# A change to a kernel

A Trainium2 kernel in raw Bass. Each change is traced through the code before it is run; then its result is given, and at the end why.

## The inputs

The reference program's inputs, by name, type and shape:

~~~text
L0_attn_x: float32 [4, 256, 256]
L0_attn_q_kernel: float32 [16, 256, 128]
L0_attn_kv_kernel: float32 [2, 8, 256, 128]
L0_attn_out_kernel: float32 [16, 128, 256]
L0_attn_q_norm_scale: float32 [128]
L0_attn_k_norm_scale: float32 [128]
L0_ffn_w_gate: float32 [256, 1024]
L0_ffn_w_up: float32 [256, 1024]
L0_ffn_w_down: float32 [1024, 256]
L1_attn_W_K: float32 [16, 128, 256]
L1_attn_W_Q: float32 [16, 128, 256]
L1_attn_W_V: float32 [16, 128, 256]
L1_attn_W_O: float32 [256, 2048]
L1_ffn_W1: float32 [1024, 256]
L1_ffn_W2: float32 [256, 1024]
L1_ffn_W3: float32 [1024, 256]
~~~

## The kernel

This version passes the check below. Parts that the changes do not touch are left out, as marked.

~~~python
from contextlib import ExitStack
import concourse.bass as bass
# ... lines 3 to 8 stand in the diff
P = 128
D = 256
NC = D // P
TOK = 1024
TILES = TOK // P
DH = 128
# ... lines 15 to 19 left out
ATTN_SCALE = 0.08838834764831845
# ... lines 21 to 23 left out
WA = (1024, 1536)
WA_FFN = 2048
WB = 512
WB_FFN = 1024
FIRST_SLOT, LOOP_FROM, LOOP_STEP, LOOPS, LAST_SLOT = -5, 11, 16, 3, 70
FIRST_TAIL = UNITS - 8 + 7
TAIL_SLOT = UNITS - 4
# ... lines 31 to 36 stand in the diff
    return it is not None or 0 <= c < UNITS
def need(eng, sem, it, c, per=1):
    if it is not None:
        eng.wait_ge(sem, it * (LOOP_STEP * per) + max(c, 1))
    elif c > 0:
        eng.wait_ge(sem, c)
def need_pairs(eng, sem, it, c, per_pair):
    if it is not None:
        eng.wait_ge(sem, it * (2 * per_pair) + c)
    elif c > 0:
        eng.wait_ge(sem, c)
def in_parts(L, it, m):
    return it is not None or FIRST_SPLIT[L] <= m < SPLIT_VALUES
def build(nc, x_in, wa, wax, wb, wdown0, w2t, consts, scales, out):
    with ExitStack() as ctx:
        def sb(name, shape, dt=F32):
            return ctx.enter_context(nc.sbuf_tensor(name, shape, dt))
        def sem(name):
            return ctx.enter_context(nc.semaphore(name))
        bank = [ctx.enter_context(nc.psum_tensor(f"bank{i}", [P, 512], F32)) for i in range(8)]
        S_BANK, PJ_BANK, TQ_BANK, PT_BANK, O_BANK, OP_BANK = 0, 2, 4, 5, 6, 7
# ... lines 58 to 61 left out
        a_w = [[sb(f"a_{part}{s}", [P, WA_FFN], F32R) for part in ("hi", "lo")] for s in range(2)]
        b_w = [[sb(f"b_{part}{s}", [P, WB_FFN], F32R) for part in ("hi", "lo")] for s in range(2)]
        with ExitStack() as whole:
# ... lines 65 to 69 left out
            v = sb1("v", [P, 2, TILES, 2 * DH])
# ... lines 71 to 84 left out
        def q_part(part, hh):
            return q_parts[:, 2 * hh + part, :]
        def k_part(part, hh, half):
            return ((k_gate[:, 0, :], k_gate[:, 1, :]), (k_last[:, 0, :], k_last[:, 1, :]),
                    (k_raw0[:, :], k_raw1[:, :]), (k_v[:, 0, :], k_v[:, 1, :]))[2 * hh + part][half]
        def v_plain(L, slot, t):
            return v[:, slot, t // 2 if L == 1 and slot == 0 else t, :]
        enc = [sb("enc_hi", [P, 2, TOK], F32R), sb("enc_lo", [P, 2, TOK], F32R)]
# ... lines 93 to 98 stand in the diff
        sumsq = sb("sumsq", [P, 2, 3])
        meansq = sb("meansq", [P, 2, 3])
        rms_r = sb("rms_r", [P, TILES, 3])
        cst = sb("cst", [P, 1536])
        scl = sb("scl", [P, 4, DH])
# ... lines 104 to 106 left out
        sin_c = cst[:, 512:768].rearrange("p (i d) -> p i d", i=2)
# ... lines 108 to 129 left out
        with ExitStack() as first_layer:
# ... lines 131 to 134 left out
            cos_t = sb0("cos_t", [P, 2, 3, DH])
            sin_t = sb0("sin_t", [P, 2, 3, DH])
        v_early = sb("v_early", [P, 2, 2, 512], F32R)
        turned = [turned0, sb("turned1", [P, 2, 2, 256], F32R)]
        def v_part(L, part, slot, e):
            if L == 0:
                return b_w[slot][part][:, WB + e * DH:WB + (e + 1) * DH]
            if e < 2:
# ... lines 143 to 149 stand in the diff
        s_sin, s_cos, s_second = (sem(n) for n in ("sin_made", "cos_made", "second_head_tables"))
        ln = {n: sem("ln_" + n) for n in ("stats", "mv", "ve", "r", "xn", "turned", "hi", "lo")}
        names = ("scores", "max", "exp", "rinv", "pt", "ptev", "pv", "ehi", "elo", "op", "opadd0", "opadd",
                 "proj", "vproj", "qkev", "vev", "sq", "ms", "rp", "rot", "radd", "roped", "tq", "tqev",
                 "a0hi", "a0", "ahi", "a", "bhi", "b", "ptlo", "vlo", "qklo")
        at = [{n: sem(f"L{L}_{n}") for n in names} for L in range(2)]
        raw_as = [[sem(f"L{L}_raw_a{s}") for s in range(2)] for L in range(2)]
        raw_bs = [[sem(f"L{L}_raw_b{s}") for s in range(2)] for L in range(2)]
        fnames = ("whi", "w", "gate", "up", "silu", "h", "abs", "cmp", "hs", "hi", "lo", "whi2", "w2", "down", "xadd")
# ... lines 159 to 164 stand in the diff
            late = [[(f"x{s}", s, main + c, c) for c in range(0, rest, 512)] for s in range(2)]
            first = [("a9", 1, c, c) for c in range(0, main, 512)]
            ps = first + late[1] if f == 0 else late[0] + late[1] + first
            if f == 1:
# ... lines 169 to 172 left out
        def pieces_until(f, last):
            return max(i + 1 for i, p in enumerate(pieces[f]) if p[0] == last)
# ... lines 175 to 180 left out
        def ln_dve_bn(dve, st, t):
            nc.vector.bn_stats(ln_stats[:, t % 4, :], x[:, t, :]).then_inc(ln["stats"], 1)
        def ln_dve_aggr(dve, st, t):
            dve.wait_ge(ln["stats"], 8 * st + t + 1)
            nc.vector.bn_aggr(ln_mv[:, t, :], ln_stats[:, t % 4, :]).then_inc(ln["mv"], 1)
        def ln_dve_ve(dve, st, t):
            dve.wait_ge(ln["mv"], 8 * st + t + 1)
            nc.vector.tensor_scalar(ln_ve[:, t:t + 1], ln_mv[:, t, 1:2], LN_EPS, None, ALU.add).then_inc(ln["ve"], 1)
        def ln_dve_stats(dve, st, *tiles):
            for step in (ln_dve_bn, ln_dve_aggr, ln_dve_ve):
# ... lines 191 to 199 stand in the diff
        def ln_pool_two(pool, st, t):
            pool.wait_ge(ln["ve"], 8 * st + t + 2)
            nc.gpsimd.tensor_tensor(ln_r[:, t:t + 2], ln_ve[:, t:t + 2], neg_half[:, 0:2], ALU.pow).then_inc(ln["r"], 2)
        def ln_pool(pool, st, t):
            i = 8 * st + t
            pool.wait_ge(ln["ve"], i + 1)
            nc.gpsimd.tensor_tensor(ln_r[:, t:t + 1], ln_ve[:, t:t + 1], neg_half[:, 0:1], ALU.pow).then_inc(ln["r"], 1)
        def ln_dve_scale(dve, st, t):
            i = 8 * st + t
            dve.wait_ge(ln["r"], i + 1)
            if i >= 4:
                dve.wait_ge(ln["turned"], i - 3)
            nc.vector.tensor_scalar(xn[:, t % 4, :], x[:, t, :], ln_mv[:, t, 0:1], ln_r[:, t:t + 1],
                                    ALU.subtract, ALU.mult).then_inc(ln["xn"], 1)
        def ln_pe(pe, st, t, bk):
            i = 8 * st + t
            pe.wait_ge(ln["xn"], i + 1)
            for c in range(NC):
                mm = pe.transpose(bank[bk][:, c * P:(c + 1) * P], xn[:, t % 4, c * P:(c + 1) * P], ident)
            mm.then_inc(ln["turned"], 1)
        def ln_act(act, st, t, bk):
            i = 8 * st + t
            act.wait_ge(ln["turned"], i + 1)
            src = bank[bk][:, 0:D].rearrange("p (c t) -> p c t", c=NC)
            nc.scalar.copy(xT[0][:, :, t * P:(t + 1) * P], src).then_inc(ln["hi"], 1)
        def ln_dve_lo(dve, st, t, bk):
            i = 8 * st + t
            dve.wait_ge(ln["hi"], i + 1)
            src = bank[bk][:, 0:D].rearrange("p (c t) -> p c t", c=NC)
            nc.vector.tensor_tensor(xT[1][:, :, t * P:(t + 1) * P], src, xT[0][:, :, t * P:(t + 1) * P].bitcast(F32),
                                    ALU.subtract).then_inc(ln["lo"], 1)
# ... lines 231 to 234 left out
        def pe_scores1(pe, it, c, b, hh):
            s, ps = at[1], bank[S_BANK + c % 2]
            q, k, ts = 2 * hh, 2 * hh + 1, slice(b * P, (b + 1) * P)
            pe.matmul(ps[:, 0:128], qk1[:, 0, q, ts], qk1[:, 0, k, ts], start=True, stop=True)
            if it is not None or c >= SPLIT_SCORES:
                k0 = b % 2 * D
                for i, (l, r) in enumerate(PASSES):
# ... lines 242 to 246 left out
        def pe_scores(pe, L, it, c):
            s = at[L]
            if live(it, c):
# ... lines 250 to 255 left out
                else:
                    need(pe, s["qkev"], it, c - u + 4 * (b // 2) + 2 * hh + 2)
                    if it is not None or c >= SPLIT_SCORES:
# ... lines 259 to 261 left out
                ps = bank[S_BANK + c % 2]
                t0 = b * D
                pe.matmul(ps[:, 0:128], qk[:, q, t0:t0 + 128], qk[:, k, t0:t0 + 128], start=True, stop=True)
                pe.matmul(ps[:, 128:384], qk[:, q, t0 + 128:t0 + 256], qk[:, k, t0:t0 + 256],
                          start=True, stop=True).then_inc(s["scores"], 1)
        def pe_output(pe, L, it, c):
            s = at[L]
            m = c - 6
            if live(it, m):
# ... lines 271 to 280 left out
                elif m == SECOND_OUTPUT_TQ:
# ... lines 282 to 284 left out
                elif m > SECOND_OUTPUT_FROM:
# ... lines 286 to 288 left out
                for h in range(2):
                    for i, (l, r) in enumerate(PASSES):
# ... lines 291 to 293 left out
        def pe_turn_probs(pe, L, it, c):
            s = at[L]
            m = c - 2
            if live(it, m):
                need(pe, s["exp"], it, 2 * m + 2, 2)
                need(pe, s["ptev"], it, m)
                if it is not None or m > FIRST_SPLIT[L]:
                    need(pe, s["ptlo"], it, (m if it is not None else min(m, SPLIT_VALUES)) - FIRST_SPLIT[L])
                for j in range(3):
                    mm = pe.transpose(bank[PT_BANK][:, j * P:(j + 1) * P], probs[:, m % 4, j * P:(j + 1) * P], ident)
                mm.then_inc(s["pt"], 1)
        def pe_values(pe, L, it, c):
            s = at[L]
            m = c - 3
            if live(it, m):
                u = m % 8
                b, hh = u // 2, u % 2
                vc = 0 if L == 0 else hh * DH
# ... lines 312 to 314 left out
                if in_parts(L, it, m):
                    need(pe, s["ptlo"], it, m + 1 - FIRST_SPLIT[L])
                    need_pairs(pe, s["vlo"], it, (m - hh + 2 - FIRST_SPLIT[L]) // 2, 4)
                    for i, (l, r) in enumerate(PASSES):
                        pe.matmul(bank[O_BANK][:, 0:256], v_part(L, l, m // 8 % 2, b)[:, vc:vc + DH], turned[L][:, r, m % 2, :],
                                  start=i == 0, stop=False, skip_group_check=True)
                else:
                    pe.matmul(bank[O_BANK][:, 0:256], v_plain(L, m // 8 % 2, 2 * b)[:, vc:vc + DH], probs_t[:, m % 2, 0:256],
                              start=True, stop=False, skip_group_check=True)
                pe.matmul(bank[O_BANK][:, 128:256], v_plain(L, m // 8 % 2, 2 * b + 1)[:, vc:vc + DH], probs_t[:, m % 2, 256:384],
                          start=False, stop=True, skip_group_check=True).then_inc(s["pv"], 1)
        def pe_turn_heads(pe, L, it, c):
            s = at[L]
            if L == 0:
                m = c + 3
                if live(it, m):
                    need(pe, s["roped"], it, m + 1)
                    need(pe, s["tqev"], it, m)
# ... lines 333 to 338 stand in the diff
                pe_turn_probs(pe, L, it, c)
                pe_output(pe, L, it, c)
                pe_values(pe, L, it, c)
                pe_scores(pe, L, it, c + 1)
                pe_turn_heads(pe, L, it, c)
                return
            if not (L == 1 and it is None and c < 2):
                pe_scores(pe, L, it, c)
            m = c + 5
            if live(it, m):
                t, slot = m % 8, (m // 8) % 2
                if t == 0:
                    if it is None and m == 0:
                        if L == 1:
                            pe.wait_ge(s["a0"], 4)
                    else:
                        need_pairs(pe, s["a"], it, 4 * (m // 8), 4)
                if it is None and m < 8 and (L == 1 or m >= 2):
                    ready = m + 1 if L == 0 else 4 * (m // 4 + 1)
                    pe.wait_ge(ln["lo"], 16 * L + ready)
                ps = bank[PJ_BANK + m % 2]
                if L == 0:
                    need(pe, s["rot"], it, m - 1)
                    if m % 2 == 0 and (it is not None or m - 2 >= FIRST_SPLIT[0]):
                        need_pairs(pe, s["vlo"], it, (m - FIRST_SPLIT[0]) // 2, 4)
                    order = [(g, p) for g in range(NC) for p in PASSES]
                    if it is None and m < 2:
# ... lines 366 to 374 stand in the diff
                else:
                    half, w = t // 4, t % 4
                    need(pe, s["qkev"], it, m - 1)
                    if it is not None or m - 2 >= SPLIT_SCORES:
                        need(pe, s["qklo"], it, m - 1 - SPLIT_SCORES)
                    for i, (g, (l, r)) in enumerate([(g, p) for g in range(NC) for p in PASSES]):
# ... lines 381 to 386 stand in the diff
                if live(it, m):
                    t, slot = m % 8, (m // 8) % 2
                    if it is None and m < 8:
                        pe.wait_ge(ln["lo"], 16 + 4 * (m // 4 + 1))
                    need(pe, s["vev"], it, m)
                    need_pairs(pe, s["vlo"], it, (m + 1) // 2, 4)
                    for i, (g, (l, r)) in enumerate([(g, p) for g in range(NC) for p in PASSES]):
# ... lines 394 to 401 left out
        def act_turned(act, L, it, m):
            s = at[L]
            if live(it, m):
                need(act, s["pt"], it, m + 1)
                need(act, s["pv"], it, m - 1)
                if in_parts(L, it, m):
                    nc.scalar.copy(turned[L][:, 0, m % 2, :], bank[PT_BANK][:, 0:256])
                    nc.scalar.copy(probs_t[:, m % 2, 256:384], bank[PT_BANK][:, 256:384]).then_inc(s["ptev"], 1)
                else:
                    nc.scalar.copy(probs_t[:, m % 2, :], bank[PT_BANK][:, 0:384]).then_inc(s["ptev"], 1)
        def act_slot(act, L, it, c):
# ... lines 413 to 416 left out
            if live(it, m):
# ... lines 418 to 421 left out
                nc.scalar.copy(enc[0][:, hh, b * D:(b + 1) * D], bank[O_BANK][:, 0:D]).then_inc(s["ehi"], 1)
            m = c + 4
            if live(it, m):
                t = m % 8
                need(act, s["proj"], it, m + 1)
                if L == 0:
                    need(act, s["ms"], it, m - 1)
                    for a in range(3):
                        nc.scalar.activation(gate[:, m % 2, a * DH:(a + 1) * DH], bank[PJ_BANK + m % 2][:, a * DH:(a + 1) * DH], ACT.Square,
                                             accum_out=sumsq[:, m % 2, a:a + 1]).then_inc(s["sq"], 1)
                    need(act, s["pv"], it, m - t % 2 - 14)
                    if t % 2 == 0 and (it is not None or m >= FIRST_SPLIT[0]):
                        nc.scalar.copy(v_part(0, 0, m // 8 % 2, t // 2), bank[PJ_BANK + m % 2][:, 384:512])
                    nc.scalar.copy(v[:, m // 8 % 2, t, 0:DH], bank[PJ_BANK + m % 2][:, 384:512]).then_inc(s["vev"], 1)
                else:
                    half, w = t // 4, t % 4
                    need(act, s["scores"], it, m - t + 4 * half - 4)
                    if it is None and m == 0:
# ... lines 440 to 442 left out
                    if it is None and m < SPLIT_SCORES:
                        nc.scalar.copy(dst, src).then_inc(s["qkev"], 1)
                    else:
                        nc.scalar.copy(dst[:, 0, :, :], src[:, 0, :, :])
                        if w % 2 == 0:
                            hi = q_part(0, w // 2)[:, half * D:(half + 1) * D].rearrange("p (b d) -> p b d", b=2)
                            nc.scalar.copy(hi, src[:, 1, :, :]).then_inc(s["qkev"], 1)
                        else:
                            nc.scalar.copy(k_part(0, w // 2, half), bank[PJ_BANK + m % 2][:, :]).then_inc(s["qkev"], 1)
                    if it is None and m == 3:
                        ln_act(act, 2, 6, LN2_BANK[6])
                        ln_act(act, 2, 7, LN2_BANK[7])
                    need(act, s["vproj"], it, m + 1)
                    need(act, s["pv"], it, m - t % 2 - 14)
                    if it is None and m == 0:
                        act.wait_ge(ff[0]["cmp"], 12)
                    elif it is None and m == 8:
                        act.wait_ge(ff[0]["down"], 12)
                    src = bank[TQ_BANK][:, 0:D]
                    if t % 2 == 0 and m // 8 % 2 == 0:
                        nc.scalar.copy(v_part(1, 0, m // 8 % 2, t // 2), src).then_inc(s["vev"], 1)
                    else:
                        if t % 2 == 0:
                            nc.scalar.copy(v_part(1, 0, m // 8 % 2, t // 2), src)
                        nc.scalar.copy(v_plain(1, m // 8 % 2, t), src).then_inc(s["vev"], 1)
# ... lines 468 to 525 left out
        def dve_maxima(dve, L, it, c):
            s = at[L]
            if live(it, c):
                b, hh = c % 8 // 2, c % 2
                for r, (c0, c1) in enumerate(((0, 128), (128, 384))):
                    scale = rms_r[:, 2 * b + r, hh:hh + 1] if L == 0 else -float(DH) ** -0.5
                    nc.vector.tensor_tensor_reduce(out=scores[:, c % 2, c0:c1], in0=bank[S_BANK + c % 2][:, c0:c1],
                                                   in1=mask[L][:, c0:c1], scale=scale, scalar=HIGH, op0=ALU.add, op1=ALU.min,
                                                   accum_out=negmax[:, c % 2, r:r + 1]).then_inc(s["max"], 1)
        def dve_slot(dve, L, it, c):
# ... lines 536 to 554 left out
            if live(it, m):
                t = m % 8
                if L == 1 and (it is not None or m >= SPLIT_SCORES):
                    need(dve, s["qkev"], it, m + 1)
                    half, w = t // 4, t % 4
                    if w % 2 == 0:
                        cs = slice(half * D, (half + 1) * D)
                        parts = [q_part(i, w // 2)[:, cs].rearrange("p (b d) -> p b d", b=2) for i in range(2)]
# ... lines 563 to 571 left out
                if L == 0:
# ... lines 573 to 575 left out
                    nc.vector.tensor_tensor(rot_a[:, m % 2, :], ps[:, 0:384],
                                            cos_t[:, t % 2, :, :].rearrange("p a d -> p (a d)"), ALU.mult)
                    need(dve, s["sq"], it, 3 * m + 3, 3)
                    need(dve, s["rp"], it, m - 1)
                    nc.vector.tensor_scalar(meansq[:, m % 2, :], sumsq[:, m % 2, :], 1.0 / DH, RMS_EPS,
                                            ALU.mult, ALU.add).then_inc(s["ms"], 1)
                    need(dve, s["radd"], it, m - 1)
                    nc.vector.tensor_tensor(
                        rot_b[:, m % 2, :].rearrange("p (a h d) -> p a h d", a=3, h=2),
                        ps[:, 0:384].rearrange("p (a h d) -> p a h d", a=3, h=2)[:, :, ::-1, :],
                        sin_t[:, t % 2, :, :].rearrange("p a (h d) -> p a h d", h=2), ALU.mult).then_inc(s["rot"], 1)
                    if t % 2 == 0 and (it is not None or m >= FIRST_SPLIT[0]):
                        nc.vector.tensor_tensor(v_part(0, 1, m // 8 % 2, t // 2), ps[:, 384:512],
                                                v_part(0, 0, m // 8 % 2, t // 2).bitcast(F32), ALU.subtract).then_inc(s["vlo"], 1)
        def split(hi, lo, src, eng, s_hi, wait, s_lo):
            nc.gpsimd.tensor_tensor(hi, src, zero[:, 0:1].broadcast_to(list(src.shape)), ALU.add).then_inc(s_hi, 1)
            wait()
            nc.gpsimd.tensor_tensor(lo, src, hi.bitcast(F32), ALU.subtract).then_inc(s_lo, 1)
        def pool_slot(pool, L, it, c):
            s = at[L]
            if L == 0:
                m = c + 3
                if live(it, m):
# ... lines 599 to 607 left out
                    nc.gpsimd.tensor_tensor(rot_a[:, m % 2, 256:384], rot_a[:, m % 2, 256:384],
                                            rms_r[:, t, 2:3].broadcast_to([P, DH]), ALU.mult).then_inc(s["roped"], 1)
            m = c + 5
            second = L == 1 and it is None and -2 <= c < 2
            if second or (it is not None or 8 <= m < 64) and m % 2 == 0:
                pair, part = (1, c + 2) if second else (m // 8 + 1, m % 8 // 2)
                w, slot = WA[L] // 4, pair % 2
# ... lines 615 to 620 stand in the diff
                        pool.wait_ge(ff[0]["up"], 16)
                cs = slice(part * w, (part + 1) * w)
                done = 4 * (pair - 1) + part + 1
# ... lines 624 to 631 stand in the diff
                    need(pool, s["op"], it, 8 * (pair - 1))
                cs = slice(part * w, (part + 1) * w)
                done = 4 * pair + part + 1
                split(b_w[slot][0][:, cs], b_w[slot][1][:, cs], raw_b[:, slot, cs], pool, s["bhi"],
                      lambda: need_pairs(pool, s["bhi"], it, done, 4), s["b"])
# ... lines 637 to 646 left out
        def pe_gate_up(pe, f, k, tiles=range(4)):
# ... lines 648 to 650 left out
            for j in tiles:
                i = 4 * k + j
                r = i % 3
                if j == 0:
                    pe.wait_ge(ln["lo"], base + 4 * (th + 1))
# ... lines 656 to 671 left out
                elif i == 0:
# ... lines 673 to 675 left out
                elif i == 1:
                    pe.wait_ge(L["rot" if f == 0 else "qkev"], UNITS)
                else:
                    pe.wait_ge(L["ptev"], UNITS)
                    pe.wait_ge(ln["lo"], base + 4)
                    if f == 0:
                        pe.wait_ge(L["opadd"], UNITS - 1)
                for up in range(2):
                    ps = bank[2 * r + up]
                    for q, (g, (l, rr)) in enumerate([(g, p) for g in range(NC) for p in PASSES]):
# ... lines 686 to 690 left out
                if i < len(turns):
                    for tile in turns[i]:
                        if tile == 4:
                            pe.wait_ge(L["elo"], UNITS)
                        elif tile == 5:
                            pe.wait_ge(L["opadd"], UNITS)
                        else:
                            pe.wait_ge(ln["lo"], base + tile - 1)
                        ln_pe(pe, 2 * f + 1, tile, 6 + tile % 2)
        def pe_gate_up_part(pe, half):
            s, cs = ff[0], slice(half * D, (half + 1) * D)
            pe.wait_ge(ln["lo"], 8 + 2 * (half + 1))
            for up in range(2):
                for q, (g, (l, rr)) in enumerate([(g, p) for g in range(NC) for p in PASSES]):
                    c0 = g * HID + up * 512
                    mm = pe.matmul(bank[up][:, cs], a_w[0][l][:, c0:c0 + P], xT[rr][:, g, cs], start=q == 0, stop=q == 5)
                if half == 1:
                    mm.then_inc(s["up" if up else "gate"], 1)
        def pe_drain0(pe):
            L = at[0]
            for t in range(4):
# ... lines 712 to 720 left out
                elif t >= 2:
                    pe.wait_ge(ln["lo"], 8 + t - 1)
# ... lines 723 to 731 left out
        def pe_down(pe, f, k, tiles=range(4)):
            s, L = ff[f], at[f]
            t = k % 2
            for tt in tiles:
                d = 4 * k + tt
                if tt == 0:
# ... lines 738 to 741 left out
                    else:
                        pe.wait_ge(s["hi"], 4 * k + 4)
                        pe.wait_ge(s["lo"], 4 * k + 4)
                        if k < 2:
                            need_pieces(pe, f, f"b{t}")
                if d < 2:
                    pe.wait_ge(ln["lo"], 16 * f + 16)
# ... lines 749 to 771 left out
        def pe_last_down1(pe):
# ... lines 773 to 775 left out
            for j in range(4):
                pe.wait_ge(s["hi"], 12 + j + 1)
                pe.wait_ge(s["lo"], 12 + j + 1)
# ... lines 779 to 819 left out
        def act_ln_gate(act, f):
            st = 2 * f + 1
# ... lines 822 to 849 left out
        def act_hi(act, k, tiles=range(4)):
# ... lines 851 to 854 left out
            for j in tiles:
                act.wait_ge(ff[1]["h"], 4 * k + j + 1)
                nc.scalar.copy(encf[0][:, j, :], hid[:, k % 2, j, :]).then_inc(ff[1]["hi"], 1)
# ... lines 858 to 901 left out
        def dve_hidden(dve, f, i):
# ... lines 903 to 910 left out
            if k >= 2 and f == 1:
                dve.wait_ge(s["hi"], 4 * k - 8 + j + 1)
                dve.wait_ge(s["lo"], 4 * k - 8 + j + 1)
            nc.vector.tensor_tensor(hidden(f, k, j), bank[2 * (i % 3) + 1][:, :], gate[:, i % 2, :],
                                    ALU.mult).then_inc(s["h"], 1)
        def dve_ln_hidden(dve, f):
            st = 2 * f + 1
# ... lines 918 to 926 left out
        def dve_drain0(dve):
# ... lines 928 to 930 left out
            def lo(t):
# ... lines 932 to 980 left out
        s_sum, s_vote = sem("beaten_sums"), sem("votes")
# ... lines 982 to 989 left out
        def dve_count(dve, k, step):
            if step == 0:
                dve.wait_ge(ff[0]["cmp"], 3 * k + 3)
                nc.vector.tensor_scalar(flags2[:, 6:8, :], flags2[:, 4:6, :], -1.0, 257.0, ALU.mult, ALU.add).then_inc(s_sum, 1)
# ... lines 994 to 999 left out
        def dve_keep(dve, k, half):
# ... lines 1001 to 1003 left out
            nc.vector.scalar_tensor_tensor(out=h, in0=votes[:, j:j + 2, :], scalar=1.5, in1=h, op0=(ALU.is_ge, ALU.is_lt)[half],
                                           op1=ALU.mult).then_inc(ff[0]["hs"], 2)
        def act_piece(act, n):
            hi, _, source = piece_views(act, 0, n)
            nc.scalar.copy(hi, source).then_inc(ff[0]["whi2"], 1)
        def dve_piece(dve, n):
            hi, lo, source = piece_views(dve, 0, n)
            dve.wait_ge(ff[0]["whi2"], n - POOL_PIECES + 1)
            nc.vector.tensor_tensor(lo, source, hi.bitcast(F32), ALU.subtract).then_inc(ff[0]["w2"], 1)
        A0 = WA[1] // 4
        def act_next_a(act):
            act.wait_ge(raw_as[1][0], 16)
            act.wait_ge(ff[0]["up"], 12)
            for part in range(4):
                cs = slice(part * A0, (part + 1) * A0)
                nc.scalar.copy(a_w[0][0][:, cs], raw_a[:, 0, cs]).then_inc(at[1]["a0hi"], 1)
        def dve_next_a(dve, *parts):
            for part in parts:
                cs = slice(part * A0, (part + 1) * A0)
                dve.wait_ge(at[1]["a0hi"], part + 1)
                nc.vector.tensor_tensor(a_w[0][1][:, cs], raw_a[:, 0, cs], a_w[0][0][:, cs].bitcast(F32),
                                        ALU.subtract).then_inc(at[1]["a0"], 1)
# ... lines 1026 to 1064 left out
        def dve_ffn1_lo(dve, k, tiles=range(4)):
            s = ff[1]
            for j in tiles:
                dve.wait_ge(s["hi"], 4 * k + j + 1)
                nc.vector.tensor_tensor(encf[1][:, j, :], hid[:, k % 2, j, :], encf[0][:, j, :].bitcast(F32),
                                        ALU.subtract).then_inc(s["lo"], 1)
# ... lines 1071 to 1087 left out
        def piece_views(eng, f, n):
# ... lines 1089 to 1095 left out
            elif what == "a9":
                eng.wait_ge(raw_as[f][1], 16 * 5)
# ... lines 1098 to 1108 left out
        def pool_piece(pool, f, n):
            hi, lo, source = piece_views(pool, f, n)
            split(hi, lo, source, pool, ff[f]["whi"], lambda: pool.wait_ge(ff[f]["whi"], n + 1), ff[f]["w"])
        def pool_piece_lo(pool, f, n):
            hi, lo, source = piece_views(pool, f, n)
            pool.wait_ge(ff[f]["whi"], n + 1)
            nc.gpsimd.tensor_tensor(lo, source, hi.bitcast(F32), ALU.subtract).then_inc(ff[f]["w"], 1)
        def late_tile(part, j):
            return part.rearrange("p (u c) -> p u c", u=2)[:, :, j * P:(j + 1) * P]
        def act_late_hi(act, j):
            act.wait_ge(s_late, 32)
            src = late_tile(hid_last[:, 0:2, :].rearrange("p j t -> p (j t)"), j)
            nc.scalar.copy(late_tile(a_w[0][0][:, HID:2 * HID], j), src).then_inc(s_late_hi, 1)
# ... lines 1122 to 1126 left out
        def act_piece_hi(act, f, n):
            hi, _, source = piece_views(act, f, n)
            nc.scalar.copy(hi, source).then_inc(ff[f]["whi"], 1)
        def pool_tail(pool, f):
            def tail(t):
                if f == 0 and t == -1:
                    pool_late_lo(pool, 0)
                if t >= 0:
                    ln_pool(pool, 2 * f + 1, t)
            return tail
        def pool_drain0(pool):
            for t in range(1, 8):
                if t < 4:
                    pool.wait_ge(ln["xn"], 8 + t)
                    pool_late_lo(pool, t)
                elif t in (5, 6):
                    pool.wait_ge(ln["xn"], 8 + t)
# ... lines 1144 to 1151 stand in the diff
                    ln_pool(nc.gpsimd, 2, t)
            if c == 5:
                nc.gpsimd.wait_ge(s_w2, 16)
                nc.gpsimd.wait_ge(ff[0]["hs"], 16)
            if 5 <= c <= 10:
# ... lines 1157 to 1163 left out
                nc.gpsimd.tensor_tensor(b[:, :, n % 2, :], a[:, :, 0, :], a[:, :, 1, :],
                                        (ALU.add, ALU.subtract)[n % 2]).then_inc(s_bf, 1)
            if 9 <= c <= 10:
                pool_piece(nc.gpsimd, 1, c - 9)
        block = ctx.enter_context(nc.Block())
# ... lines 1169 to 1176 stand in the diff
                    slot = pair % 2
                    if L == 1 and it is None and pair < 2:
                        if pair == 1:
                            need_pieces(sp, 0, "a9")
                    if it is None and pair == 2:
                        sp.wait_ge(s["a0"], 1 if L == 0 else 4)
                    else:
                        need_pairs(sp, s["a"], it, 4 * (pair - 2), 4)
                    n = pair if it is None else it * 2 + pair
                    if not (L == 0 and it is None and pair == 0):
                        sp.dma_start(raw_a[:, slot, 0:WA[L]], wa[L][n]).then_inc(raw_as[L][slot], 16)
                def load_b(it, pair):
                    slot = pair % 2
                    n = pair if it is None else it * 2 + pair
                    if L == 1 and it is None and pair < 2:
                        sp.wait_ge(ff[0]["down"], 12 + 4 * pair)
                    if it is not None or pair < PAIRS:
                        need_pairs(sp, s["b"], it, 4 * (pair - 1), 4)
                        sp.dma_start(raw_b[:, slot, 0:WB], wb[L][n]).then_inc(raw_bs[L][slot], 16)
                def load(it, pair):
                    load_a(it, pair)
                    load_b(it, pair)
# ... lines 1199 to 1206 left out
                def load_late():
                    late = (WA_FFN - WA[L]) // 512
                    for h in range(2):
                        sp.dma_start(hid_last[:, late * h:late * (h + 1), :].rearrange("p j t -> p (j t)"),
                                     wax[L][h]).then_inc(s_late, 16)
                if L == 1:
                    sp.wait_ge(ff[0]["down"], 16)
# ... lines 1214 to 1218 left out
                with sp.Fori(0, 2) as it:
                    load(it, 4)
                    load(it, 5)
                if L == 0:
                    sp.dma_start(w2_a[:, :, :].rearrange("p a d -> p (a d)"), w2t).then_inc(s_w2, 16)
                load(None, 8)
                load(None, 9)
                if L == 0:
                    for h in range(2):
                        sp.wait_ge(s["b"], 28 + 4 * h)
                        sp.dma_start(raw_b[:, h, :], wdown0[h]).then_inc(raw_bs[0][h], 16)
            o_v = out.rearrange("(t p) d -> p t d", p=P)
            sp.wait_ge(ff[1]["xadd"], 8)
            sp.dma_start(o_v[:, 0:4, :], x[:, 0:4, :]).then_inc(s_out, 16)
            for t in range(4, 8):
                sp.wait_ge(ff[1]["xadd"], 8 + t + 1)
                sp.dma_start(o_v[:, t, :], x[:, t, :]).then_inc(s_out, 16)
            sp.wait_ge(s_out, 5 * 16)
        @block.gpsimd
        def _(pool):
            nc.gpsimd.memset(zero[:, :], 0.0).then_inc(s_zero, 1)
# ... lines 1240 to 1251 stand in the diff
            pool_drain0(pool)
            for t in range(4):
                ln_pool(pool, 2, t)
            slots(pool, 1, pool_slot, pool_head, pool_tail(pool, 1))
            for n in range(2, 5):
                pool_piece_lo(pool, 1, n)
            for n in range(5, len(pieces[1])):
                if pieces[1][n][0] == "b1" and pieces[1][n - 1][0] == "b0":
                    pool.wait_ge(ff[1]["lo"], 4)
                pool_piece(pool, 1, n)
        QA = WA[0] // 4
        @block.scalar
        def _(act):
            act.dma_start(cst[:, 0:256], consts[:, 0:256]).then_inc(s_ident, 16)
            act.dma_start(raw_a[:, 0, 0:WA[0]], wa[0][0]).then_inc(raw_as[0][0], 16)
            act.dma_start(scl[:, :, :], scales).then_inc(s_scl, 16)
            act.dma_start(cst[:, 256:768], consts[:, 256:768]).then_inc(s_rope, 16)
            act.dma_start(cst[:, 768:1536], consts[:, 768:1536]).then_inc(s_mask, 16)
            act.wait_ge(raw_as[0][0], 16)
# ... lines 1271 to 1291 stand in the diff
                            ln_act(act, 2, t, LN2_BANK[t])
                def tail(t):
                    if 2 <= t < 6:
                        if t == 2:
# ... lines 1296 to 1298 left out
                        ln_act(act, 2 * L + 1, t - 2, PJ_BANK + t % 2)
# ... lines 1300 to 1302 left out
                        act_piece_hi(act, 1, t - 3)
                slots(act, L, act_slot, head, tail)
                if L == 0:
                    act_drain0(act)
# ... lines 1307 to 1330 stand in the diff
            dve.wait_ge(s_cos, 2)
            dve.wait_ge(s_second, 2)
            for L in range(2):
                def tail(t):
                    st, c = 2 * L + 1, t + FIRST_TAIL
                    if t < 0:
                        return
                    if t > 0:
# ... lines 1339 to 1341 left out
                        ln_dve_scale(dve, st, t - 1)
                    dve.wait_ge(at[L]["opadd"], UNITS - 8 + t + 1)
                    ln_dve_bn(dve, st, t)
                    if 2 <= t < 6:
                        ln_dve_lo(dve, st, t - 2, PJ_BANK + t % 2)
                    ln_dve_aggr(dve, st, t)
                    ln_dve_ve(dve, st, t)
                    if t == 1:
                        dve_rinv(dve, L, None, c)
                def head(c):
# ... lines 1352 to 1377 stand in the diff
                        dve_count(dve, 3, 1)
                        dve_keep(dve, 3, 0)
                    elif L == 1 and c == -3:
                        dve_keep(dve, 3, 1)
                    elif L == 1 and c == -2:
                        for t in range(4, 10):
                            if t < 8:
                                dve_xadd(dve, 0, 3, t - 4)
                                dve.wait_ge(ff[0]["xadd"], 8 + t + 1)
                                ln_dve_stats(dve, 2, t)
                            if 5 <= t < 9:
                                ln_dve_scale(dve, 2, t - 1)
                            if t >= 6:
                                ln_dve_lo(dve, 2, t - 2, LN2_BANK[t - 2])
                slots(dve, L, dve_slot, head, tail)
                if L == 0:
                    dve_drain0(dve)
# ... lines 1395 to 1411 stand in the diff
                        pe.wait_ge(ff[0]["xadd"], 13)
                        ln_pe(pe, 2, 4, LN2_BANK[4])
                        pe_last_down0(pe, 3)
                        pe.wait_ge(ff[0]["xadd"], 14)
                        ln_pe(pe, 2, 5, LN2_BANK[5])
                    elif L == 1 and c == -2:
                        pe.wait_ge(ln["lo"], 20)
                        ln_pe(pe, 2, 6, LN2_BANK[6])
                        pe_scores(pe, 1, None, 0)
                        pe.wait_ge(ln["lo"], 21)
                        ln_pe(pe, 2, 7, LN2_BANK[7])
                        pe.wait_ge(ff[0]["xadd"], 16)
                        pe_scores(pe, 1, None, 1)
                def tail(t):
                    if L == 1 and 1 <= t < 5:
                        pe_hadamard(pe, t - 1)
                    if 1 <= t < 5:
# ... lines 1429 to 1433 left out
                        elif t >= 3:
                            pe.wait_ge(ln["lo"], 8 * (2 * L + 1) + t - 2)
                        ln_pe(pe, 2 * L + 1, t - 1, PJ_BANK + (t - 1) % 2)
# ... lines 1437 to 1440 left out
def shape_constants(np):
# ... lines 1442 to 1452 left out
    frac = np.arange(0, DH, 2, dtype=np.float32) / np.float32(DH)
# ... lines 1454 to 1456 left out
    cos = np.concatenate([cos, cos], 1).reshape(2, P, DH).transpose(1, 0, 2).reshape(P, 2 * DH)
    sin = np.concatenate([-sin, sin], 1).reshape(2, P, DH).transpose(1, 0, 2).reshape(P, 2 * DH)
    return np.concatenate([ident, had, cos, sin, mask0, mask1], 1).astype(np.float32)
def kernel(**inputs):
# ... lines 1461 to 1478 left out
    wb0 = a["L0_attn_out_kernel"].reshape(PAIRS, 2, DH, D).transpose(0, 2, 1, 3).reshape(PAIRS, P, -1)
    wb1 = a["L1_attn_W_O"].T.reshape(PAIRS, 2, DH, D).transpose(0, 2, 1, 3).reshape(PAIRS, P, -1)
# ... lines 1481 to 1483 left out
    swap = np.roll(np.arange(DH), DH // 2)
    scales = np.broadcast_to(np.stack([sq, sk, sq[swap], sk[swap]])[None], (P, 4, DH))
# ... lines 1486 to 1497 left out
~~~

## The check

Each version is built for the chip and then run in the instruction-level simulator with its race detector on. The run must end, and the outputs must be finite and agree with the reference within bounds. A version can fail by a data race, a semaphore race, a deadlock, NaN or inf, wrong values, a read of memory that it has not written, or a refusal by the build. The simulator fills memory that was never written with NaN and refuses most reads of bytes that still belong to an earlier tile.

## Change 1, to the kernel above

~~~diff
--- before.py
+++ after.py
@@ -3,6 +3,7 @@
 from concourse import mybir
 F32 = mybir.dt.float32
 F32R = mybir.dt.float32r
+BF16 = mybir.dt.bfloat16
 U8, U16 = mybir.dt.uint8, mybir.dt.uint16
 ALU = mybir.AluOpType
 ACT = mybir.ActivationFunctionType
@@ -31,6 +32,8 @@
 SECOND_OUTPUT_FROM, SECOND_OUTPUT_TQ = UNITS - 10, UNITS - 6
 FIRST_SPLIT, SPLIT_VALUES = (8, 0), UNITS - 8
 SPLIT_SCORES = 8
+FIRST_B = (0, 1, 2, 4)
+WARM_UP = (11, 2, 3)
 HI_HI, HI_LO, LO_HI = (0, 0), (0, 1), (1, 0)
 PASSES = (HI_HI, HI_LO, LO_HI)
 def live(it, c):
@@ -93,6 +96,7 @@
         scores = sb("scores", [P, 2, 384])
         probs = sb("probs", [P, 4, 384])
         probs_t = sb("probs_t", [P, 2, 384])
+        blank = probs[:, 0, :].bitcast(BF16)
         negmax = sb("negmax", [P, 2, 2])
         rowsum = sb("rowsum", [P, 16, 2])
         rinv = sb("rinv", [P, 16, 2])
@@ -143,7 +147,7 @@
                 return v_early[:, slot, part, e * D:(e + 1) * D]
             return b_w[slot][part][:, WB + (e - 2) * D:WB + (e - 1) * D]
         w2_b = work[:, 0:8 * D].rearrange("p (a d) -> p a d", d=D)
-        s_x = [sem(f"x_loaded{i}") for i in range(4)]
+        s_x = [sem(f"x_loaded{i}") for i in range(5)]
         s_ident, s_rope, s_mask = sem("identity_loaded"), sem("rotation_loaded"), sem("masks_loaded")
         s_scl, s_w2 = sem("scales_loaded"), sem("w2_loaded")
         s_zero, s_half, s_scq = (sem(n) for n in ("zero_set", "half_set", "qscale_made"))
@@ -159,6 +163,7 @@
         ff = [{n: sem(f"F{f}_{n}") for n in fnames} for f in range(2)]
         s_late, s_late_hi, s_late_lo = (sem("late_columns_" + n) for n in ("loaded", "high", "low"))
         s_bf, s_hadmm, s_hadev = (sem(n) for n in ("butterfly", "had_product", "w2_made"))
+        s_blank = sem("blank_set")
         s_out = sem("stored")
         def ffn_pieces(f):
             rest, main = WA_FFN - WA[f], WA[f]
@@ -191,9 +196,12 @@
                 for t in tiles:
                     step(dve, st, t)
         def ln_dve_stats_two(dve, st, t):
-            for step in (ln_dve_bn, ln_dve_aggr):
-                for i in (t, t + 1):
-                    step(dve, st, i)
+            for i in (t, t + 1):
+                ln_dve_bn(dve, st, i)
+            ln_dve_aggr_two(dve, st, t)
+        def ln_dve_aggr_two(dve, st, t):
+            for i in (t, t + 1):
+                ln_dve_aggr(dve, st, i)
             dve.wait_ge(ln["mv"], 8 * st + t + 2)
             nc.vector.tensor_scalar(ln_ve[:, t:t + 2].unsqueeze(2), ln_mv[:, t:t + 2, 1:2], LN_EPS, None,
                                     ALU.add).then_inc(ln["ve"], 2)
@@ -333,6 +341,9 @@
                     for j in range(3):
                         mm = pe.transpose(bank[TQ_BANK][:, j * P:(j + 1) * P], rot_a[:, m % 2, j * P:(j + 1) * P], ident)
                     mm.then_inc(s["tq"], 1)
+        def pe_warm_up(pe, n):
+            for _ in range(n):
+                pe.matmul(bank[S_BANK][:, :], blank[:, 0:P], blank[:, 0:512], start=True, stop=True)
         def pe_slot(pe, L, it, c):
             s = at[L]
             if c >= TAIL_SLOT:
@@ -366,9 +377,12 @@
                         order = [(g, p) for p in PASSES for g in range(NC)]
                     for i, (g, (l, r)) in enumerate(order):
                         if it is None and m < 2 and g == 0:
-                            for part, sem in (((l, r) == HI_HI, s["a0hi"]), ((l, r) == HI_LO, s["a0"])):
-                                if part:
-                                    pe.wait_ge(sem, 1)
+                            if (l, r) == HI_HI:
+                                pe.wait_ge(s["a0hi"], 1)
+                            elif (l, r) == HI_LO:
+                                if m == 0:
+                                    pe_warm_up(pe, WARM_UP[2])
+                                pe.wait_ge(s["a0"], 1)
                             pe.wait_ge(ln["lo" if l else "hi"], m + 1)
                         mm = pe.matmul(ps[:, :], xT[l][:, g, t * P:(t + 1) * P], a_w[slot][r][:, g * 512:(g + 1) * 512],
                                        start=i == 0, stop=i == 5)
@@ -381,6 +395,10 @@
                         mm = pe.matmul(ps[:, :], a_w[slot][l][:, g * 768 + w * P:g * 768 + (w + 1) * P],
                                        xT[r][:, g, half * 512:(half + 1) * 512], start=i == 0, stop=i == 5)
                 mm.then_inc(s["proj"], 1)
+            if L == 0 and it is None and c in (-2, 0):
+                for t in (c + 6, c + 7):
+                    pe.wait_ge(ln["lo"], t - 1)
+                    ln_pe(pe, 0, t, 6 + t % 2)
             pe_output(pe, L, it, c)
             if L == 1:
                 m = c + 5
@@ -615,6 +633,8 @@
                 if part == 0:
                     need_pairs(pool, raw_as[L][slot], it, 16 * (pair // 2 + 1), 8)
                     need(pool, s["proj"], it, 8 * (pair - 1))
+                    if L == 0 and it is None and pair == 2:
+                        pool.wait_ge(s["a"], 4)
                     if L == 1:
                         need(pool, s["vproj"], it, 8 * (pair - 1))
                     if L == 1 and it is None and pair == 1:
@@ -624,8 +644,9 @@
                 split(a_w[slot][0][:, cs], a_w[slot][1][:, cs], raw_a[:, slot, cs], pool, s["ahi"],
                       lambda: need_pairs(pool, s["ahi"], it, done, 4), s["a"])
             m = c - 6
-            if (it is not None or -8 <= m < 56) and m % 2 == 0:
-                pair, part = m // 8 + 1, m % 8 // 2
+            first = L == 0 and it is None and c < 6
+            if c in FIRST_B if first else (it is not None or -8 <= m < 56) and m % 2 == 0:
+                pair, part = (0, FIRST_B.index(c)) if first else (m // 8 + 1, m % 8 // 2)
                 w, slot = WB // 4, pair % 2
                 if part == 0:
                     need_pairs(pool, raw_bs[L][slot], it, 16 * (pair // 2 + 1), 8)
@@ -1144,8 +1165,8 @@
                     pool_piece_lo(pool, 0, t - 5)
                 ln_pool(pool, 1, t)
         def pool_head0(c):
-            if c in (-3, -2):
-                ln_pool_two(nc.gpsimd, 0, 10 + 2 * c)
+            if c in (-3, -1):
+                ln_pool_two(nc.gpsimd, 0, c + 7)
         def pool_head(c):
             if c == -3:
                 for t in range(4, 8):
@@ -1169,8 +1190,10 @@
         @block.sync
         def _(sp):
             x_v = x_in.rearrange("(t p) d -> p t d", p=P)
-            for i in range(4):
-                sp.dma_start(x[:, 2 * i:2 * i + 2, :], x_v[:, 2 * i:2 * i + 2, :]).then_inc(s_x[i], 16)
+            for i, (t0, t1) in enumerate(((0, 1), (1, 2), (2, 4), (4, 6), (6, 8))):
+                if i == 3:
+                    sp.wait_ge(raw_as[0][0], 16)
+                sp.dma_start(x[:, t0:t1, :], x_v[:, t0:t1, :]).then_inc(s_x[i], 16)
             for L in range(2):
                 s = at[L]
                 def load_a(it, pair):
@@ -1240,12 +1263,15 @@
             nc.gpsimd.memset(neg_half[:, :], -0.5).then_inc(s_half, 1)
             pool.wait_ge(s_zero, 1)
             pool.wait_ge(s_half, 1)
-            ln_pool_two(pool, 0, 0)
+            for t in range(2):
+                ln_pool(pool, 0, t)
+            pool.wait_ge(s_scq, 1)
             pool.wait_ge(s_rope, 16)
-            pool.wait_ge(s_scq, 1)
             for a in (0, 2):
                 nc.gpsimd.tensor_tensor(cos_t[:, :, a, :], cos_c, scl[:, a // 2, :].unsqueeze(1).broadcast_to([P, 2, DH]),
                                         ALU.mult).then_inc(s_cos, 1)
+                nc.gpsimd.tensor_tensor(sin_t[:, :, a, :], sin_c, scl[:, 2 + a // 2, :].unsqueeze(1).broadcast_to([P, 2, DH]),
+                                        ALU.mult).then_inc(s_sin, 1)
                 if a == 0:
                     ln_pool_two(pool, 0, 2)
             slots(pool, 0, pool_slot, pool_head0, pool_tail(pool, 0))
@@ -1271,21 +1297,19 @@
             nc.scalar.copy(a_w[0][0][:, 0:WA[0]], raw_a[:, 0, 0:WA[0]]).then_inc(at[0]["a0hi"], 1)
             for t in range(2):
                 ln_act(act, 0, t, 4 + t)
+            act.wait_ge(s_cos, 1)
+            nc.scalar.copy(cos_t[:, :, 1, :], cos_t[:, :, 0, :]).then_inc(s_second, 1)
             act.wait_ge(s_sin, 1)
             nc.scalar.copy(sin_t[:, :, 1, :], sin_t[:, :, 0, :]).then_inc(s_second, 1)
-            act.wait_ge(s_cos, 1)
-            nc.scalar.copy(cos_t[:, :, 1, :], cos_t[:, :, 0, :]).then_inc(s_second, 1)
             for L in range(2):
                 def head(c):
-                    if L == 0 and c == -4:
-                        for t in (2, 3):
-                            ln_act(act, 0, t, 4 + t)
-                    elif L == 0 and -2 <= c < 2:
-                        ln_act(act, 0, c + 6, 6 + c % 2)
-                    if L == 0 and -3 <= c < 1:
-                        if c == -3:
+                    if L == 0 and c in (-4, -2, 0):
+                        for t in (c + 6, c + 7):
+                            ln_act(act, 0, t, 6 + t % 2)
+                    if L == 0 and -2 <= c < 2:
+                        if c == -2:
                             act.wait_ge(raw_as[0][1], 16)
-                        cs = slice((c + 3) * QA, (c + 4) * QA)
+                        cs = slice((c + 2) * QA, (c + 3) * QA)
                         nc.scalar.copy(a_w[1][0][:, cs], raw_a[:, 1, cs]).then_inc(at[0]["ahi"], 1)
                     elif L == 1 and c == -2:
                         for t in (4, 5):
@@ -1307,24 +1331,23 @@
                 (act_ffn0, act_ffn1)[L](act)
         @block.vector
         def _(dve):
-            dve.wait_ge(s_x[0], 16)
-            ln_dve_stats_two(dve, 0, 0)
+            nc.vector.memset(probs[:, 0, :], 0.0).then_inc(s_blank, 1)
+            for t in range(2):
+                dve.wait_ge(s_x[t], 16)
+                ln_dve_stats(dve, 0, t)
             ln_dve_scale(dve, 0, 0)
+            dve.wait_ge(s_x[2], 16)
+            ln_dve_bn(dve, 0, 2)
             ln_dve_scale(dve, 0, 1)
+            dve.wait_ge(s_scl, 16)
+            nc.vector.tensor_scalar(scl[:, 0::2, :], scl[:, 0::2, :], -ATTN_SCALE, None, ALU.mult).then_inc(s_scq, 1)
+            ln_dve_bn(dve, 0, 3)
+            ln_dve_aggr_two(dve, 0, 2)
             dve.wait_ge(at[0]["a0hi"], 1)
             nc.vector.tensor_tensor(a_w[0][1][:, 0:WA[0]], raw_a[:, 0, 0:WA[0]], a_w[0][0][:, 0:WA[0]].bitcast(F32),
                                     ALU.subtract).then_inc(at[0]["a0"], 1)
             ln_dve_lo(dve, 0, 0, 4)
             ln_dve_lo(dve, 0, 1, 5)
-            dve.wait_ge(s_scl, 16)
-            nc.vector.tensor_scalar(scl[:, 0::2, :], scl[:, 0::2, :], -ATTN_SCALE, None, ALU.mult).then_inc(s_scq, 1)
-            dve.wait_ge(s_x[1], 16)
-            ln_dve_stats_two(dve, 0, 2)
-            dve.wait_ge(s_rope, 16)
-            dve.wait_ge(s_scq, 1)
-            for a in (0, 2):
-                nc.vector.tensor_tensor(sin_t[:, :, a, :], sin_c, scl[:, 2 + a // 2, :].unsqueeze(1).broadcast_to([P, 2, DH]),
-                                        ALU.mult).then_inc(s_sin, 1)
             ln_dve_scale(dve, 0, 2)
             ln_dve_scale(dve, 0, 3)
             dve.wait_ge(s_sin, 2)
@@ -1352,26 +1375,27 @@
                     if L == 0 and c == -4:
                         for t in (2, 3):
                             ln_dve_lo(dve, 0, t, 4 + t)
-                        dve.wait_ge(s_x[2], 16)
+                        dve.wait_ge(s_x[3], 16)
                         ln_dve_stats_two(dve, 0, 4)
                     elif L == 0 and c == -3:
                         ln_dve_scale(dve, 0, 4)
                         ln_dve_scale(dve, 0, 5)
-                        dve.wait_ge(s_x[3], 16)
+                    elif L == 0 and c == -2:
+                        ln_dve_lo(dve, 0, 4, 6)
+                        ln_dve_lo(dve, 0, 5, 7)
+                        dve.wait_ge(s_x[4], 16)
                         ln_dve_stats_two(dve, 0, 6)
-                        ln_dve_lo(dve, 0, 4, 6)
-                    elif L == 0 and -2 <= c < 2:
-                        if c < 0:
-                            ln_dve_scale(dve, 0, c + 8)
-                        if c == -2:
-                            ln_dve_lo(dve, 0, 5, 7)
-                        elif c >= 0:
-                            ln_dve_lo(dve, 0, c + 6, 6 + c % 2)
+                    elif L == 0 and c == -1:
+                        ln_dve_scale(dve, 0, 6)
+                        ln_dve_scale(dve, 0, 7)
+                    elif L == 0 and c == 0:
+                        ln_dve_lo(dve, 0, 6, 6)
+                        ln_dve_lo(dve, 0, 7, 7)
                     if L == 0 and c == -1:
                         dve.wait_ge(s_mask, 16)
-                    if L == 0 and -3 <= c < 1:
-                        cs = slice((c + 3) * QA, (c + 4) * QA)
-                        dve.wait_ge(at[0]["ahi"], c + 4)
+                    if L == 0 and -1 <= c < 3:
+                        cs = slice((c + 1) * QA, (c + 2) * QA)
+                        dve.wait_ge(at[0]["ahi"], c + 2)
                         nc.vector.tensor_tensor(a_w[1][1][:, cs], raw_a[:, 1, cs], a_w[1][0][:, cs].bitcast(F32),
                                                 ALU.subtract).then_inc(at[0]["a"], 1)
                     if L == 1 and c == -4:
@@ -1395,17 +1419,17 @@
                 (dve_ffn0, dve_ffn1)[L](dve)
         @block.tensor
         def _(pe):
+            pe.wait_ge(s_blank, 1)
+            pe_warm_up(pe, WARM_UP[0])
             pe.wait_ge(s_ident, 16)
-            for t in range(2):
-                ln_pe(pe, 0, t, 4 + t)
+            ln_pe(pe, 0, 0, 4)
+            pe_warm_up(pe, WARM_UP[1])
+            ln_pe(pe, 0, 1, 5)
             for L in range(2):
                 def head(c):
                     if L == 0 and c == -4:
                         for t in (2, 3):
                             ln_pe(pe, 0, t, 4 + t)
-                    elif L == 0 and -3 <= c < 1:
-                        pe.wait_ge(ln["lo"], c + 6)
-                        ln_pe(pe, 0, c + 7, 7 + c // 2 * 2 - c)
                     elif L == 1 and c == -3:
                         for tt in range(3):
                             pe_last_down0(pe, tt)
~~~

### Trace

1. Inventory.
- Names and semaphores: BF16, FIRST_B, WARM_UP; `blank`, a bf16 view of `probs[:, 0, :]`; `s_blank`; `s_x` grows to five.
- LayerNorm statistics: `ln_dve_stats_two` is split and gains `ln_dve_aggr_two`.
- PE: `pe_warm_up` writes bank 0. Projection waits on a0hi/a0 are rewritten with a warm-up for m = 0. Transposes of tiles 4 to 7 move into `pe_slot` at c = -2 and 0, banks 6 and 7.
- Pool: a wait `s["a"] >= 4` before pair 2; b parts of pair 0 at c = 0, 1, 2, 4; heads at -3 and -1; the sin tables move here from DVE; tiles 0 and 1 are taken singly.
- SP: x comes in five DMAs, with a wait on `raw_as[0][0]` before the fourth.
- ACT: second-head copies are swapped; ln_act runs in pairs at -4, -2, 0; ahi parts at c = -2..1.
- DVE: memset of `probs` slot 0, reordered prologue, new heads; a parts at c = -1..2.

2. `blank` operands. `probs[:, 0, :]` holds 384 fp32, so 768 bf16; `blank[:, 0:P]` and `blank[:, 0:512]` fit. Stationary is 128x128 and moving is 128x512, and the output `bank[S_BANK][:, :]` is 512 fp32, one whole 2 KiB bank. The memset covers all 384 words before `.then_inc(s_blank, 1)`, and PE waits on it. The bytes are zero, so no NaN. No new storage is added.

3. Can exp overwrite `probs` slot 0 while a warm-up reads it? The last warm-up is inside projection m = 0 at c = -5. The softmax of unit 0 comes after the scores of unit 0, a later PE instruction. The PSUM page of the Trainium skill says matmuls start and complete in program order, so the `scores` increment covers the warm-ups, and the memset with them through `s_blank`.

4. Does the warm-up disturb an open group? The third warm-up sits inside the group of bank 2, but writes bank 0. By that same page `start` clears bits of its own bank only. Nobody reads bank 0 before the scores, which start afresh. Prologue transposes use banks 4 and 5. No collision.

5. Projection waits, m = 0: order is p outer, g inner. (HI_HI, g=0) waits a0hi 1 and hi 1; (HI_LO, g=0) warms up, then waits a0 1 and hi 1; (LO_HI, g=0) waits lo 1. For m = 1 the same with hi 2 and lo 2, without the warm-up. Every earlier wait survives.

6. Prologue statistics. DVE: tile 0 gives stats 1, mv 1, ve 1; tile 1 gives 2, 2, 2. Pool `ln_pool` waits ve 1 then 2, raising r to 1 and 2. DVE scale 0 needs r 1. Then `s_x[2]`, bn 2, scale 1 with r 2, the scl scaling, bn 3; `ln_dve_aggr_two(dve, 0, 2)` waits stats 3 and 4, then mv 4, and ve becomes 4. ln_stats slots are 0, 1, 2, 3. Tiles 4 and 5 reuse slots 0 and 1 after mv waits. The ve pair write touches columns 2 and 3, and Pool's earlier reads are of 0 and 1: disjoint.

7. Tables. Pool waits `s_scq` 1 and `s_rope` 16. Is the scl DMA ordered for rows 1 and 3, which DVE does not scale? DVE waited `s_scl` 16 before its increment of `s_scq`, so yes. cos 0, sin 0, `ln_pool_two(pool, 0, 2)` with ve 4, cos 2, sin 2. ACT waits `s_cos` 1, then `s_sin` 1, and writes slice 1 from slice 0; Pool writes slice 2 meanwhile. DVE waits s_sin 2, s_cos 2, s_second 2. Does Pool need anything DVE gives only after that? ve 4 is given before. No cycle. Pool operands are SBUF only.

8. x loads: tiles 0 / 1 / 2-3 / 4-5 / 6-7 on s_x 0 to 4; DVE waits 0, 1, 2, then 3 at head -4 and 4 at head -2. SP's wait on `raw_as[0][0]` is met by ACT's own DMA; the next DMA on that semaphore is issued by SP after a0, so 16 is unambiguous.

9. Tiles 4 to 7 by bank. PE at c = -2: t = 4 waits lo 3 (tile 2 left bank 6), t = 5 waits lo 4 (tile 3 left bank 7). At c = 0: t = 6 waits lo 5, t = 7 waits lo 6. ACT uses `6 + t % 2`: 6, 7, 6, 7; for t = 2, 3 it matches PE's `4 + t`. DVE lo uses 6, 7, 6, 7. lo follows hi, so both readers are out before each rewrite. Values first write bank 6 at c = 3, after projection m = 7 at c = 2 waited lo 8.

10. Is there a cycle now that the transposes follow the projection? PE slot -2 does m = 3: it needs lo 4 (DVE head -4) and rot 2. DVE head -2 blocks in `ln_dve_lo(dve, 0, 4, 6)` until that PE slot gets there. So rot of unit 1 must come before DVE head -2. The line that sets m for DVE's rotation is left out. ACT evacuates with `m = c + 4`, and Pool's and PE's `m = c + 3` need rotated heads in slot c; a DVE index of c + 4 fits, giving rot 2 after slot -3. With c + 4, PE slot 0 (m = 5) needs rot 4, given at DVE slot -1, before head 0 blocks: closes.
xn for 4 and 5: head -3, r 6 from Pool head -3 with ve 6 from DVE head -4. For 6 and 7: DVE head -1, r 8 from Pool head -1, where `c + 7` is 6, ve 8 from head -2. turned 3 and 4 are already given. PE m = 4 at c = -1 waits lo 5 from head -2; m = 6 at c = 1 waits lo 7 from head 0. All forward.

11. Pair 1 of a: ACT ahi 1..4 at heads -2..1; DVE waits `c + 2` = 1..4 at -1..2. PE m = 8 at c = 3 needs a 4, given at DVE head 2. Could Pool's pair-2 increments mix with them? Pool part 0 is at c = 3 and now has `pool.wait_ge(s["a"], 4)`, which implies ahi 4 too. SP reloads raw_a slot 1 only after a 4.

12. FIRST_B: c = 0, 1, 2, 4 give pair 0 parts 0..3, done 1..4. c = 6 falls in the other branch: m = 0, pair 1, part 0, done 5. L = 1 and loop trips keep the old rule. The output of unit 0 is at c = 6, after the last part at 4. `load_b` of pair 2 waits b 4, met at c = 4 as before.

13. Weighing: no fault was found. The riskiest new access is the rewrite of banks 6 and 7 by the moved transposes, closed by `pe.wait_ge(ln["lo"], t - 1)`. The residual doubts are the unseen DVE unit index of step 10 and acceptance of the size-changing bitcast. The forecast is a pass.

Verdict before the run: it passes the check (chance of passing: 87 in 100).

### Result

The version passed the check. It also gave the right result on a Trainium2 chip.

## Why change 1 passed

A near version failed with a semaphore race:

~~~text
SemaphoreRace: Pool (I-288) increments semaphore 151:L0_a from 4 to 5 and is not ordered after PE (I-5025)'s wait for it >= 4, which can be met by DVE (I-2880) (incremented it to 4) and also by this update: on hardware the wait may pass after either.
~~~

From that version to this one:

~~~diff
--- before.py
+++ after.py
@@ -634,4 +634,6 @@
                     need_pairs(pool, raw_as[L][slot], it, 16 * (pair // 2 + 1), 8)
                     need(pool, s["proj"], it, 8 * (pair - 1))
+                    if L == 0 and it is None and pair == 2:
+                        pool.wait_ge(s["a"], 4)
                     if L == 1:
                         need(pool, s["vproj"], it, 8 * (pair - 1))
~~~

The easiest place to break is `at[0]["a"]`. Its first four increments come from DVE (pair 1) and the fifth from Pool (pair 2, part 0). The change moves DVE's parts from heads -3..0 to heads -1..2 (`if L == 0 and -1 <= c < 3`), while Pool still starts pair 2 at c = 3.

By the message, Pool's other waits do not cover DVE's fourth part; some of them (lines 599 to 607) are left out. `need(pool, s["proj"], it, 8 * (pair - 1))` asks for proj 8, that is projection m = 7. That projection needs rot 6. If DVE's unit index is c + 4 (its line is left out), rot 6 comes in DVE slot 1, after old head 0 but before new head 2. The raw load of pair 2 waits only for a0.

So in the near version Pool's increment could be among those that carry the count to 4. PE's wait for 4, likely projection m = 8, could then be met without DVE's last part. The message says this: PE's `>= 4` "can be met by DVE" and "also by this update".

`pool.wait_ge(s["a"], 4)` and the `if` above it are the only differing lines. It holds Pool's increment until DVE's four have landed, so 4 means DVE is done. The deciding rule, from the message, is that an increment which a wait does not count, but by which it can also be met, must be ordered after that wait or after the increments that it counts. In the kernel before the change, the earlier DVE heads likely gave that order through rot and proj.

The trace in hindsight. The forecast was right. Step 11 decided it: it asked whether pair 2's increments could mix with DVE's and closed this with `pool.wait_ge(s["a"], 4)`. It did not show that proj 8 alone falls short, which is what makes the line necessary. Step 10 rested on a left-out line, guessing a DVE index of c + 4. The pass settles that no deadlock arises there, and that the build accepts the size-changing bitcast left open in step 13.

To carry over. When one engine's last increments of a shared semaphore move later, check that the next engine's first increment is still ordered after them or after the wait that counts them; a wait on another semaphore that once implied it may no longer do so.
